# A change to a kernel

A Trainium2 kernel in raw Bass. Each change is traced through the code before it is run; then its result is given, and at the end why.

## The inputs

The reference program's inputs, by name, type and shape:

~~~text
x: float32 [32, 32, 256]
cond_2048: float32 [32, 256]
L0_cond_W_ih: float32 [256, 768]
L0_cond_W_hh: float32 [256, 768]
L0_cond_b_ih: float32 [768]
L0_cond_b_hh: float32 [768]
L0_ffn_w_router: float32 [256, 128]
L0_ffn_w_gate: float32 [256, 1024]
L0_ffn_w_up: float32 [256, 1024]
L0_ffn_w_down: float32 [128, 256]
L0_ffn_amplitudes: float32 [128, 8, 2]
L0_ffn_expert_scale: float32 [128]
L0_ffn_shared_w_gate: float32 [256, 256]
L0_ffn_shared_w_up: float32 [256, 256]
L0_ffn_shared_w_down: float32 [256, 256]
~~~

## The kernel

This version passes the check below. Parts that the changes do not touch are left out, as marked.

~~~python
from contextlib import ExitStack
import concourse.bass as bass
from concourse import mybir
F32 = mybir.dt.float32
F32R = mybir.dt.float32r
BF16 = mybir.dt.bfloat16
ALU = mybir.AluOpType
ACT = mybir.ActivationFunctionType
B, T, D = 32, 32, 256
P = 128
Q = 32
NJ = P // Q
FJ = D // NJ
KB = D // P
TC = P // B
NC = T // TC
E, K, I = 128, 8, 128
TOPK, EPS = 4, 1e-8
UW = 256
# ... lines 20 to 27 stand in the diff
    with ExitStack() as ctx:
        def sb(name, shape, dt=F32):
            return ctx.enter_context(nc.sbuf_tensor(name, shape, dt))
        def bank(name):
            return ctx.enter_context(nc.psum_tensor(name, [P, 512], F32))
        def sem(name):
            return ctx.enter_context(nc.semaphore(name))
        whh = sb("whh", [P, KB, 3 * D])
        wih = sb("wih", [P, KB, 3 * D])
        wraw = sb("wraw", [P, KB, WCOLS])
        whi = sb("whi", [P, KB, WCOLS], F32R)
        wlo = sb("wlo", [P, KB, WCOLS], F32R)
        draw = sb("draw", [P, 3, D])
        dhi_w = sb("dhi_w", [P, 3, D], F32R)
        dlo_w = sb("dlo_w", [P, 3, D], F32R)
        bi4 = sb("bi4", [NJ, 3, FJ])
        bh4 = sb("bh4", [NJ, 3, FJ])
        bsum = sb("bsum", [NJ, 3, 4 * FJ])
# ... lines 46 to 52 stand in the diff
        psum_k = sb("psum_k", [P, 1])
        prec = sb("prec", [P, 1])
        scale_e = sb("scale_e", [P, 1])
        mix = sb("mix", [P, K])
        xj = sb("xj", [P, T, FJ])
# ... lines 58 to 63 stand in the diff
        hTlo = sb("hTlo", [P, 2, KB, TC, B], F32R)
        hhalf = sb("hhalf", [P, FJ])
        trz = sb("trz", [P, 2 * FJ])
        m = sb("m", [P, FJ])
        pre = sb("pre", [P, FJ])
        sc_mul = sb("sc_mul", [P, FJ, 2])
        sc_add = sb("sc_add", [P, FJ, 2])
        sc_out = sb("sc_out", [P, FJ, 2])
        th = sb("th", [P, 2, UW])
        p1 = sb("p1", [P, 2, UW])
        q = sb("q", [P, 2, K * I])
        shared = sb("shared", [P, 2, 2 * I])
        lx = sb("lx", [P, E + TOPK])
        v8 = sb("v8", [P, 8])
        keys = sb("keys", [P, 8])
        negmax = sb("negmax", [P, 1])
# ... lines 80 to 87 left out
        coef = sb("coef", [P, 2, K])
        qc = sb("qc", [P, K * I])
        half = sb("half", [P, 4 * I])
        quarter = sb("quarter", [P, 2 * I])
        mixed = sb("mixed", [P, I])
        dhi = sb("dhi", [P, 3, P], F32R)
        dlo = sb("dlo", [P, 3, P], F32R)
        ot = sb("ot", [P, 2, D])
        gates = [bank("gates0"), bank("gates1")]
        unit_bank = [bank(f"unit{n}") for n in range(NB)]
# ... lines 98 to 105 stand in the diff
        ld_mix = sem("ld_mix")
        ld_unit = [sem(f"ld_unit{u}") for u in range(NU)]
# ... lines 108 to 113 stand in the diff
        x_turned = sem("x_turned")
        w_hi = sem("w_hi")
        w_lo = sem("w_lo")
        gates_ready = sem("gates_ready")
        rz_ready = sem("rz_ready")
# ... lines 119 to 121 left out
        blend_ready = sem("blend_ready")
# ... lines 123 to 127 left out
        logits_ready = sem("logits_ready")
        unit_ready = sem("unit_ready")
        th_ready = sem("th_ready")
        p1_ready = sem("p1_ready")
        q_ready = sem("q_ready")
        topk_step = sem("topk_step")
# ... lines 134 to 137 left out
        coef_ready = sem("coef_ready")
        pool_mix = sem("pool_mix")
        turned_ready = sem("turned_ready")
        dhi_ready = sem("dhi_ready")
        dlo_ready = sem("dlo_ready")
# ... lines 143 to 188 stand in the diff
        def _(pool):
            pool.memset(pick[:, :, :], 0.0).then_inc(const_ready, 1)
            pool.memset(bias3[:, :], 0.0).then_inc(const_ready, 1)
            pool.memset(ident[:, :], 0.0).then_inc(const_ready, 1)
# ... lines 193 to 204 stand in the diff
                c, k = t // TC, t % TC
                pool.wait_ge(hT_ready, t + 2)
                if k == 0 and c >= 2:
                    pool.wait_ge(unit_ready, NU * (c - 1))
                pool.tensor_copy(hThi[:, c % 2, :, k, :], hT[:, c % 2, :, k, :]).then_inc(hThi_ready, 1)
                pool.wait_ge(hThi_ready, t + 1)
                pool.tensor_tensor(hTlo[:, c % 2, :, k, :], hT[:, c % 2, :, k, :],
                                   hThi[:, c % 2, :, k, :].bitcast(F32), ALU.subtract).then_inc(hTlo_ready, 1)
            def mix_basis(p):
                pool.wait_ge(coef_ready, p + 1)
                pool.wait_ge(q_ready, NU * p + NU - 1)
                pool.tensor_tensor(qc[:, :].rearrange("p (k i) -> p k i", k=K),
                                   q[:, p % 2, :].rearrange("p (k i) -> p k i", k=K),
                                   coef[:, p % 2, :].rearrange("p (k o) -> p k o", o=1).to_broadcast([P, K, I]),
                                   ALU.mult).then_inc(pool_mix, 1)
                pool.wait_ge(pool_mix, 4 * p + 1)
                pool.tensor_tensor(half[:, :], qc[:, 0:4 * I], qc[:, 4 * I:8 * I], ALU.add).then_inc(pool_mix, 1)
                pool.wait_ge(pool_mix, 4 * p + 2)
                pool.tensor_tensor(quarter[:, :], half[:, 0:2 * I], half[:, 2 * I:4 * I], ALU.add)\
                    .then_inc(pool_mix, 1)
                pool.wait_ge(pool_mix, 4 * p + 3)
                if p >= 1:
# ... lines 227 to 259 stand in the diff
                act.wait_ge(ld_down, 32)
                act.activation(dhi_w[:, :, :], draw[:, :, :], ACT.Copy).then_inc(w_hi, 1)
            def tanh_gate(n):
                act.wait_ge(unit_ready, n + 1)
                if n >= 2:
# ... lines 265 to 272 stand in the diff
                act.wait_ge(emT_turned, p + 1)
                act.activation(emT[:, :], route[:, EMT], ACT.Copy).then_inc(emT_ready, 1)
            def hi_turned(p):
                act.wait_ge(turned_ready, p + 1)
                if p >= 1:
                    act.wait_ge(down_ready, p)
                act.activation(dhi[:, :, :], turned[:, 0:3 * P].rearrange("p (a b) -> p a b", a=3), ACT.Copy)\
                    .then_inc(dhi_ready, 1)
            def slot(c, k):
                p = c - 1
                if c == 0:
                    if k == 1:
                        hi_router()
                        hi_unit(0)
                    if k == 2:
                        hi_unit(1)
                        hi_unit(2)
# ... lines 290 to 324 stand in the diff
                g = gates[t % 2]
                for j in range(NJ):
                    pe.matmul(g[Q * j:Q * (j + 1), 0:4 * FJ], pick[0:2 * Q + NJ, j, :], bias3[0:2 * Q + NJ, :],
                              start=True, stop=False, skip_group_check=True)
                for s in range(KB):
                    for j in range(NJ):
# ... lines 331 to 336 stand in the diff
                for s in range(KB):
                    for j in range(NJ):
                        st = hT0[:, B * s:B * (s + 1)] if t == 0 else hT[:, (t - 1) // TC % 2, s, (t - 1) % TC, :]
                        last = pe.matmul(g[Q * j:Q * (j + 1), HN:HN + 3 * FJ], st,
                                         whh[:, s, :].rearrange("p (g j c) -> p j g c", g=3, j=NJ)[:, j],
                                         start=False, stop=(s == KB - 1), skip_group_check=True)
                last.then_inc(gates_ready, 1)
            def three(dst, p, cols, blocks):
                for s in blocks:
                    for n, (st, w) in enumerate(((hThi, whi), (hThi, wlo), (hTlo, whi))):
                        last = pe.matmul(dst, st[:, p % 2, s, :, :].rearrange("p t b -> p (t b)"), w[:, s, cols],
                                         start=(s == 0 and n == 0), stop=(s == KB - 1 and n == 2))
                return last
            def logits(p):
                pe.wait_ge(hTlo_ready, TC * (p + 1))
                if p == 0:
                    pe.wait_ge(w_lo, 1)
                else:
# ... lines 355 to 361 stand in the diff
                    pe.wait_ge(q_ready, n - NB + 1)
                last = three(unit_bank[n % NB][:, :], p, slice(2 * UW * u, 2 * UW * (u + 1)), blocks)
# ... lines 364 to 370 stand in the diff
                    pe.wait_ge(mix_step, 6)
                pe.wait_ge(emT_ready, p + 1)
# ... lines 373 to 383 stand in the diff
                if p >= 1:
                    pe.wait_ge(out_ready, p)
                for a in range(3):
                    for n, (st, w) in enumerate(((dhi, dhi_w), (dhi, dlo_w), (dlo, dhi_w))):
                        last = pe.matmul(down[:, 0:D], st[:, a, :], w[:, a, :],
                                         start=(a == 0 and n == 0), stop=(a == 2 and n == 2))
# ... lines 390 to 439 stand in the diff
                              ALU.add).then_inc(bias_step, 1)
            dve.tensor_copy(bsum[:, 0, IN:IN + FJ], bi4[:, 2, :]).then_inc(bias_step, 1)
            dve.wait_ge(bias_step, 3)
            for a in range(3):
                dve.tensor_copy(bpart[:, a, :], bsum[:, a, :]).then_inc(bias_step, 1)
                dve.wait_ge(bias_step, 4 + 3 * a)
                dve.tensor_copy(bias3[Q * a:Q * a + NJ, :], bpart[:, a, :]).then_inc(bias_step, 1)
                if a < 2:
# ... lines 448 to 458 stand in the diff
                dve.wait_ge(rz_ready, t + 1)
                dve.scalar_tensor_tensor(out=m[:, :], in0=trz[:, 0:FJ], scalar=1.0, in1=g[:, HN:HN + FJ],
# ... lines 461 to 472 stand in the diff
                                       sc_add[:, :, :].rearrange("p f a -> p (f a)"),
                                       0.0, ALU.mult, ALU.add).then_inc(h_ready, 1)
                dve.wait_ge(h_ready, t + 1)
                if k == 0 and c >= 2:
                    dve.wait_ge(hTlo_ready, TC * (c - 1))
                dve.transpose(hT[:, c % 2, :, k, :], sc_out[:, :, 1]).then_inc(hT_ready, 1)
                dve.tensor_scalar(hhalf[:, :], sc_out[:, :, 1], 0.5, None, ALU.mult).then_inc(hhalf_ready, 1)
            def lo_router():
                dve.wait_ge(w_hi, 1)
                dve.tensor_tensor(wlo[:, :, ROUTER:WCOLS], wraw[:, :, ROUTER:WCOLS],
                                  whi[:, :, ROUTER:WCOLS].bitcast(F32), ALU.subtract).then_inc(w_lo, 1)
# ... lines 484 to 492 left out
            def mixing_table():
                dve.wait_ge(ld_mix, 32)
                dve.tensor_tensor(amp2[:, :, :], amp[:, :, :], amp[:, :, :], ALU.mult).then_inc(mix_step, 1)
                dve.wait_ge(mix_step, 1)
                dve.tensor_tensor(pk[:, :], amp2[:, :, 0], amp2[:, :, 1], ALU.add).then_inc(mix_step, 1)
                dve.wait_ge(mix_step, 2)
                dve.tensor_reduce(psum_k[:, :], pk[:, :], mybir.AxisListType.X, ALU.add).then_inc(mix_step, 1)
                dve.wait_ge(mix_step, 3)
                dve.tensor_scalar(prec[:, :], psum_k[:, :], EPS, None, ALU.add).then_inc(mix_step, 1)
                dve.wait_ge(mix_step, 4)
                dve.reciprocal(prec[:, :], prec[:, :]).then_inc(mix_step, 1)
# ... lines 504 to 546 stand in the diff
                dve.tensor_scalar(coef[:, p % 2, :], route[:, COEF], rec[:, :], None, ALU.mult)\
                    .then_inc(coef_ready, 1)
            def lo_turned(p):
                dve.wait_ge(dhi_ready, p + 1)
                dve.tensor_tensor(dlo[:, :, :], turned[:, 0:3 * P].rearrange("p (a b) -> p a b", a=3),
                                  dhi[:, :, :].bitcast(F32), ALU.subtract).then_inc(dlo_ready, 1)
            def residual(p):
                dve.wait_ge(down_ready, p + 1)
                if p == 0:
                    dve.wait_ge(ld_xtok, 16 * TC)
                if p >= 2:
                    dve.wait_ge(stored[p % 2], 16 * TC * (p // 2))
# ... lines 559 to 570 stand in the diff
                        lo_unit(0)
                    if k == 2:
                        lo_unit(1)
                        lo_unit(2)
# ... lines 575 to 612 stand in the diff
_OUT = ((B, T, D), 'float32')
# ... lines 614 to 629 left out
~~~

## The check

Each version is built for the chip and then run in the instruction-level simulator with its race detector on. The run must end, and the outputs must be finite and agree with the reference within bounds. A version can fail by a data race, a semaphore race, a deadlock, NaN or inf, wrong values, a read of memory that it has not written, or a refusal by the build. The simulator fills memory that was never written with NaN and refuses most reads of bytes that still belong to an earlier tile.

## Change 1, to the kernel above

~~~diff
--- before.py
+++ after.py
@@ -20,8 +20,10 @@
 NU = K * I // UW + 1
 ROUTER = 2 * UW * NU
 WCOLS = ROUTER + E
+RING = 2
 NB = 3
 LOWEST, HIGHEST = -3.0e38, 3.0e38
+EARLY = 2
 HN, R, Z, IN = 0, FJ, 2 * FJ, 3 * FJ
 def build(nc, x, cond, w_ih, w_hh, b_ih, b_hh, w_router, w_gate, w_up, w_down, amplitudes, expert_scale,
           sw_gate, sw_up, sw_down, out):
@@ -46,7 +48,11 @@
         bpart = sb("bpart", [NJ, 3, 4 * FJ], BF16)
         bias3 = sb("bias3", [P, 4 * FJ], BF16)
         pick = sb("pick", [P, NJ, Q], BF16)
+        pick_tok = sb("pick_tok", [P, NJ, P], BF16)
         ident = sb("ident", [P, P])
+        ident_r = sb("ident_r", [P, P], F32R)
+        wih_hi = sb("wih_hi", [P, KB, 3 * D], F32R)
+        wih_lo = sb("wih_lo", [P, KB, 3 * D], F32R)
         amp = sb("amp", [P, K, 2])
         amp2 = sb("amp2", [P, K, 2])
         pk = sb("pk", [P, K])
@@ -58,6 +64,11 @@
         xT = sb("xT", [P, T, FJ])
         xtok = sb("xtok", [P, NC, D])
         h0 = sb("h0", [P, FJ])
+        x_hi = sb("x_hi", [P, 2, KB, B, TC], F32R)
+        x_lo = sb("x_lo", [P, 2, KB, B, TC], F32R)
+        gi_raw = sb("gi_raw", [P, NJ, 4 * FJ])
+        gi_halves = sb("gi_halves", [P, 2, NJ, 2, 4 * FJ], F32R)
+        gi = sb("gi", [P, RING, TC, 2, 4 * FJ], F32R)
         hT0 = sb("hT0", [P, FJ])
         hT = sb("hT", [P, 2, KB, TC, B])
         hThi = sb("hThi", [P, 2, KB, TC, B], F32R)
@@ -98,8 +109,12 @@
         route = bank("route")
         turned = bank("turned")
         down = bank("down")
+        gi_bank = [turned, down]
         LOGITS, EMT, COEF = slice(0, E), slice(E, 2 * E), slice(2 * E, 2 * E + K)
-        ld_rec = sem("ld_rec")
+        ld_bias = sem("ld_bias")
+        ld_wih = sem("ld_wih")
+        ld_whh = sem("ld_whh")
+        ld_h0 = sem("ld_h0")
         ld_x0 = sem("ld_x0")
         ld_x1 = sem("ld_x1")
         ld_xtok = sem("ld_xtok")
@@ -108,6 +123,18 @@
         ld_router = sem("ld_router")
         ld_down = sem("ld_down")
         const_ready = sem("const_ready")
+        ident_ready = sem("ident_ready")
+        wih_split = sem("wih_split")
+        xhi_ready = sem("xhi_ready")
+        xlo_ready = sem("xlo_ready")
+        gi_psum = sem("gi_psum")
+        gi_copied = sem("gi_copied")
+        gi_hi = sem("gi_hi")
+        gi_lo = sem("gi_lo")
+        gi_loaded = [sem(f"gi_loaded{n}") for n in range(RING)]
+        omz_ready = sem("omz_ready")
+        lx_ready = sem("lx_ready")
+        tail_mix = sem("tail_mix")
         whh_scaled = sem("whh_scaled")
         bias_step = sem("bias_step")
         mix_step = sem("mix_step")
@@ -143,46 +170,68 @@
         down_ready = sem("down_ready")
         out_ready = sem("out_ready")
         stored = [sem("stored0"), sem("stored1")]
-        TOPK_STEPS = 8
+        TOPK_STEPS = 7
         SPLITS = NU + 2
         block = ctx.enter_context(nc.Block())
-        def rows(w, j):
-            return w[FJ * j:FJ * (j + 1), :].rearrange("(s c) n -> c s n", s=KB)
+        def rows(w, s):
+            return w.rearrange("(j s c) n -> s j c n", j=NJ, s=KB)[s]
+        def gi_slot(n):
+            return [(0, 2 * n - 2), (0, 2 * n - 2)] if n <= EARLY else [(n - EARLY, 0), (n - EARLY, 1)]
+        def gi_due(c, k):
+            return [(n, a) for n in range(1, NC) for a in range(2) if gi_slot(n)[a] == (c, k)]
+        def xprep_slot(n):
+            return (0, 1) if n == 2 else (n - EARLY - 1, 3)
+        def after(c, k):
+            return (c, k - 1) if k else (c - 1, TC - 1)
+        def unit_order(p):
+            return list(range(NU)) if p < NC - 1 else [NU - 1] + list(range(NU - 1))
         @block.sync
         def _(sp):
             for j in range(NJ):
-                quad = slice(Q * j, Q * (j + 1))
-                sp.dma_start(xj[quad, 0:TC, :], x[:, 0:TC, FJ * j:FJ * (j + 1)]).then_inc(ld_x0, 16)
-                src = rows(w_ih, j)
-                sp.dma_start(wih[quad, :, :], src).then_inc(ld_rec, 16)
+                sp.dma_start(xj[Q * j:Q * (j + 1), 0:2 * TC, :], x[:, 0:2 * TC, FJ * j:FJ * (j + 1)])\
+                    .then_inc(ld_x0, 16)
+            for s in range(KB):
+                sp.dma_start(wih[:, s, :], rows(w_ih, s)).then_inc(ld_wih, 16)
+            for s in range(KB):
+                sp.dma_start(whh[:, s, 0:D], rows(w_hh, s)[:, :, 2 * D:3 * D]).then_inc(ld_whh, 16)
+                sp.dma_start(whh[:, s, D:3 * D], rows(w_hh, s)[:, :, 0:2 * D]).then_inc(ld_whh, 16)
             for j in range(NJ):
-                quad = slice(Q * j, Q * (j + 1))
-                src = rows(w_hh, j)
-                sp.dma_start(whh[quad, :, 0:D], src[:, :, 2 * D:3 * D]).then_inc(ld_rec, 16)
-                sp.dma_start(whh[quad, :, D:3 * D], src[:, :, 0:2 * D]).then_inc(ld_rec, 16)
-            for j in range(NJ):
-                quad = slice(Q * j, Q * (j + 1))
-                sp.dma_start(xj[quad, TC:T, :], x[:, TC:T, FJ * j:FJ * (j + 1)]).then_inc(ld_x1, 16)
-            for j in range(NJ):
-                sp.dma_start(wraw[Q * j:Q * (j + 1), :, ROUTER:WCOLS], rows(w_router, j)).then_inc(ld_router, 16)
+                sp.dma_start(xj[Q * j:Q * (j + 1), 2 * TC:T, :], x[:, 2 * TC:T, FJ * j:FJ * (j + 1)])\
+                    .then_inc(ld_x1, 16)
+            for s in range(KB):
+                sp.dma_start(wraw[:, s, ROUTER:WCOLS], rows(w_router, s)).then_inc(ld_router, 16)
             for u in range(NU):
                 g, up, at = (w_gate, w_up, UW * u) if u < NU - 1 else (sw_gate, sw_up, 0)
-                for j in range(NJ):
-                    quad = slice(Q * j, Q * (j + 1))
-                    c0 = 2 * UW * u
-                    sp.dma_start(wraw[quad, :, c0:c0 + UW], rows(g, j)[:, :, at:at + UW]).then_inc(ld_unit[u], 16)
-                    sp.dma_start(wraw[quad, :, c0 + UW:c0 + 2 * UW], rows(up, j)[:, :, at:at + UW])\
+                c0 = 2 * UW * u
+                for s in range(KB):
+                    sp.dma_start(wraw[:, s, c0:c0 + UW], rows(g, s)[:, :, at:at + UW]).then_inc(ld_unit[u], 16)
+                    sp.dma_start(wraw[:, s, c0 + UW:c0 + 2 * UW], rows(up, s)[:, :, at:at + UW])\
                         .then_inc(ld_unit[u], 16)
             sp.dma_start(draw[:, 0, :], w_down).then_inc(ld_down, 16)
             sp.dma_start(draw[:, 1:3, :], sw_down.rearrange("(s p) n -> p s n", p=P)).then_inc(ld_down, 16)
             for t in range(TC):
                 sp.dma_start(xtok[Q * t:Q * (t + 1), :, :],
                              x.rearrange("b (c t) d -> t b c d", t=TC)[t]).then_inc(ld_xtok, 16)
-            for p in range(NC):
+            def relayout(n):
+                sp.wait_ge(gi_lo, 2 * n)
+                if n > RING:
+                    sp.wait_ge(gates_ready, TC * (n - RING + 1))
+                for j in range(NJ):
+                    sp.dma_start(gi[Q * j:Q * (j + 1), (n - 1) % RING].bitcast(F32)
+                                 .rearrange("b t a n -> b t (a n)"),
+                                 gi_halves[:, n % 2, j].bitcast(F32).rearrange("p a n -> p (a n)"))\
+                        .then_inc(gi_loaded[(n - 1) % RING], 16)
+            def store(p):
                 sp.wait_ge(out_ready, p + 1)
                 for t in range(TC):
                     sp.dma_start(out[:, TC * p + t, :], ot[Q * t:Q * (t + 1), p % 2, :])\
                         .then_inc(stored[p % 2], 16)
+            for n in range(1, RING + 2):
+                relayout(n)
+            for p in range(NC):
+                if RING + 2 + p < NC:
+                    relayout(RING + 2 + p)
+                store(p)
             for parity in range(2):
                 sp.wait_ge(stored[parity], 16 * TC * (NC // 2))
         @block.gpsimd
@@ -193,12 +242,14 @@
             pool.memset(sc_mul[:, :, :], 0.0).then_inc(const_ready, 1)
             pool.memset(lx[:, E:E + TOPK], LOWEST).then_inc(const_ready, 1)
             pool.memset(keys[:, TOPK:8], LOWEST).then_inc(const_ready, 1)
-            pool.wait_ge(const_ready, 3)
+            pool.memset(pick_tok[:, :, :], 0.0).then_inc(const_ready, 1)
+            pool.wait_ge(const_ready, 7)
             for a in range(3):
-                pool.affine_select(out=pick[:, :, :], in_=pick[:, :, :], compare_op=ALU.not_equal, fill=1.0,
-                                   base=-Q * a, pattern=[[-1, NJ], [0, Q]], channel_multiplier=1)\
-                    .then_inc(const_ready, 1)
-                pool.wait_ge(const_ready, 7 + a)
+                for which, width in ((pick, Q), (pick_tok, P)):
+                    pool.affine_select(out=which[:, :, :], in_=which[:, :, :], compare_op=ALU.not_equal, fill=1.0,
+                                       base=-Q * a, pattern=[[-1, NJ], [0, width]], channel_multiplier=1)\
+                        .then_inc(const_ready, 1)
+                pool.wait_ge(const_ready, 9 + 2 * a)
             pool.affine_select(out=ident[:, :], in_=ident[:, :], compare_op=ALU.not_equal, fill=1.0,
                                base=0, pattern=[[-1, P]], channel_multiplier=1).then_inc(const_ready, 1)
             def halves(t):
@@ -227,33 +278,80 @@
                     pool.wait_ge(turned_ready, p)
                 pool.tensor_tensor(mixed[:, :], quarter[:, 0:I], quarter[:, I:2 * I], ALU.add)\
                     .then_inc(pool_mix, 1)
-            for t in range(T):
-                halves(t)
-                if t % TC == 0 and t >= 2 * TC:
-                    mix_basis(t // TC - 2)
+            def lo_x(n):
+                pool.wait_ge(xhi_ready, n)
+                pool.tensor_tensor(x_lo[:, n % 2].rearrange("p s b t -> p t s b"),
+                                   xT[:, TC * n:TC * (n + 1), :].rearrange("p t (s b) -> p t s b", s=KB),
+                                   x_hi[:, n % 2].bitcast(F32).rearrange("p s b t -> p t s b"),
+                                   ALU.subtract).then_inc(xlo_ready, 1)
+            def lo_gi(n, a):
+                pool.wait_ge(gi_hi, 2 * (n - 1) + a + 1)
+                pool.tensor_tensor(gi_halves[:, n % 2, 2 * a:2 * a + 2, 1, :], gi_raw[:, 2 * a:2 * a + 2, :],
+                                   gi_halves[:, n % 2, 2 * a:2 * a + 2, 0, :].bitcast(F32),
+                                   ALU.subtract).then_inc(gi_lo, 1)
+            pool.wait_ge(wih_split, 1)
+            pool.tensor_tensor(wih_lo[:, 1, :], wih[:, 1, :], wih_hi[:, 1, :].bitcast(F32), ALU.subtract)\
+                .then_inc(wih_split, 1)
+            lo_x(1)
+            for c in range(NC):
+                for k in range(TC):
+                    halves(TC * c + k)
+                    for n, a in gi_due(*after(c, k)):
+                        lo_gi(n, a)
+                    for n in range(2, NC):
+                        if xprep_slot(n) == (c, k):
+                            lo_x(n)
+                    if k == 0 and c >= 2:
+                        mix_basis(c - 2)
             mix_basis(NC - 2)
-            mix_basis(NC - 1)
         @block.scalar
         def _(act):
             for name, dst in ((b_ih, bi4), (b_hh, bh4)):
-                act.dma_start(dst[:, :, :], name.rearrange("(g j c) -> j g c", g=3, j=NJ)).then_inc(ld_rec, 16)
+                act.dma_start(dst[:, :, :], name.rearrange("(g j c) -> j g c", g=3, j=NJ)).then_inc(ld_bias, 16)
             for j in range(NJ):
-                act.dma_start(h0[Q * j:Q * (j + 1), :], cond[:, FJ * j:FJ * (j + 1)]).then_inc(ld_x0, 16)
+                act.dma_start(h0[Q * j:Q * (j + 1), :], cond[:, FJ * j:FJ * (j + 1)]).then_inc(ld_h0, 16)
+            act.wait_ge(const_ready, 14)
+            act.activation(ident_r[:, :], ident[:, :], ACT.Copy).then_inc(ident_ready, 1)
+            act.wait_ge(ld_wih, 16 * KB)
+            act.activation(wih_hi[:, :, :], wih[:, :, :], ACT.Copy).then_inc(wih_split, 1)
+            def hi_x(n):
+                act.wait_ge(x_turned, 1 if n == 1 else 2)
+                if n >= 3:
+                    act.wait_ge(gi_psum, 2 * (n - 2))
+                act.activation(x_hi[:, n % 2].rearrange("p s b t -> p t s b"),
+                               xT[:, TC * n:TC * (n + 1), :].rearrange("p t (s b) -> p t s b", s=KB),
+                               ACT.Copy).then_inc(xhi_ready, 1)
+            hi_x(1)
+            act.wait_ge(ld_whh, 16 * 2 * KB)
+            act.activation(whh[:, :, 0:D], whh[:, :, 0:D], ACT.Copy, scale=0.5).then_inc(whh_scaled, 1)
             act.dma_start(amp[:, :, :], amplitudes).then_inc(ld_mix, 16)
             act.dma_start(scale_e[:, :], expert_scale.rearrange("(e o) -> e o", o=1)).then_inc(ld_mix, 16)
-            act.wait_ge(ld_rec, 16 * (3 * NJ + 2))
-            act.activation(whh[:, :, 0:D], whh[:, :, 0:D], ACT.Copy, scale=0.5).then_inc(whh_scaled, 1)
+            def evacuate_gi(n, a):
+                i = 2 * (n - 1) + a
+                act.wait_ge(gi_psum, i + 1)
+                if i >= 2:
+                    act.wait_ge(gi_lo, i - 1)
+                act.activation(gi_raw[:, 2 * a:2 * a + 2, :],
+                               gi_bank[a][:, :].rearrange("p (j n) -> p j n", j=2), ACT.Copy).then_inc(gi_copied, 1)
+                act.wait_ge(gi_copied, i + 1)
+                if n >= 3 and a == 0:
+                    act.wait_ge(gi_loaded[(n - 3) % RING], 16 * NJ * ((n - 3) // RING + 1))
+                act.activation(gi_halves[:, n % 2, 2 * a:2 * a + 2, 0, :], gi_raw[:, 2 * a:2 * a + 2, :],
+                               ACT.Copy).then_inc(gi_hi, 1)
             def tanh_rz(t):
                 act.wait_ge(gates_ready, t + 1)
                 act.activation(trz[:, :], gates[t % 2][:, R:R + 2 * FJ], ACT.Tanh, scale=0.5).then_inc(rz_ready, 1)
+                act.wait_ge(rz_ready, t + 1)
+                act.activation(sc_mul[:, :, 1], trz[:, FJ:2 * FJ], ACT.Copy, bias=0.5, scale=-0.5)\
+                    .then_inc(omz_ready, 1)
             def tanh_n(t):
                 act.wait_ge(pre_ready, t + 1)
                 act.activation(sc_add[:, :, 0], pre[:, :], ACT.Tanh).then_inc(n_ready, 1)
             def hi_router():
-                act.wait_ge(ld_router, 16 * NJ)
+                act.wait_ge(ld_router, 16 * KB)
                 act.activation(whi[:, :, ROUTER:WCOLS], wraw[:, :, ROUTER:WCOLS], ACT.Copy).then_inc(w_hi, 1)
             def hi_unit(u):
-                act.wait_ge(ld_unit[u], 16 * 2 * NJ)
+                act.wait_ge(ld_unit[u], 16 * 2 * KB)
                 cols = slice(2 * UW * u, 2 * UW * (u + 1))
                 act.activation(whi[:, :, cols], wraw[:, :, cols], ACT.Copy).then_inc(w_hi, 1)
             def hi_down():
@@ -265,8 +363,11 @@
                     act.wait_ge(p1_ready, n - 1)
                 act.activation(th[:, n % 2, :], unit_bank[n % NB][:, 0:UW], ACT.Tanh, scale=0.5)\
                     .then_inc(th_ready, 1)
+            def copy_logits(p):
+                act.wait_ge(logits_ready, p + 1)
+                act.activation(lx[:, 0:E], route[:, LOGITS], ACT.Copy).then_inc(lx_ready, 1)
             def softmax_exp(p):
-                act.wait_ge(topk_step, TOPK_STEPS * p + 4)
+                act.wait_ge(topk_step, TOPK_STEPS * p + 3)
                 act.activation(ex[:, :], lx[:, 0:E], ACT.Exp, bias=negmax[:, :], accum_out=exsum[:, :])\
                     .then_inc(ex_ready, 1)
             def copy_emT(p):
@@ -290,35 +391,45 @@
                     if k == 3:
                         hi_unit(3)
                         hi_unit(4)
-                    return
-                if k == 0:
+                elif k == 0:
+                    copy_logits(p)
                     if p >= 1:
                         tanh_gate(NU * p - 1)
-                    if p < NC:
-                        softmax_exp(p)
+                    softmax_exp(p)
                     if p == 0:
                         hi_down()
-                if k == 1 and p < NC:
+                elif k == 1:
                     tanh_gate(NU * p)
-                if k == 2:
-                    if p < NC:
-                        tanh_gate(NU * p + 1)
-                        copy_emT(p)
+                elif k == 2:
+                    tanh_gate(NU * p + 1)
+                    copy_emT(p)
                     if p >= 1:
                         hi_turned(p - 1)
-                if k == 3 and p < NC:
+                elif k == 3:
                     tanh_gate(NU * p + 2)
                     tanh_gate(NU * p + 3)
+                for n, a in gi_due(*after(c, k)):
+                    evacuate_gi(n, a)
+                for n in range(2, NC):
+                    if xprep_slot(n) == (c, k):
+                        hi_x(n)
             for c in range(NC):
                 for k in range(TC):
                     t = TC * c + k
                     tanh_rz(t)
                     tanh_n(t)
                     slot(c, k)
-            for k in range(TC):
-                slot(NC, k)
-            slot(NC + 1, 0)
-            slot(NC + 1, 2)
+            p = NC - 1
+            copy_logits(p)
+            tanh_gate(NU * p - 1)
+            softmax_exp(p)
+            tanh_gate(NU * p)
+            tanh_gate(NU * p + 1)
+            copy_emT(p)
+            hi_turned(p - 1)
+            for u in range(2, NU):
+                tanh_gate(NU * p + u)
+            hi_turned(p)
         @block.tensor
         def _(pe):
             def x_part(t):
@@ -331,6 +442,37 @@
                         pe.matmul(g[Q * j:Q * (j + 1), R:4 * FJ], xT[:, t, B * s:B * (s + 1)],
                                   wih[:, s, :].rearrange("p (g j c) -> p j g c", g=3, j=NJ)[:, j],
                                   start=False, stop=False, skip_group_check=True)
+            def gi_part(n, a):
+                dst = gi_bank[a]
+                i = 2 * (n - 1) + a
+                if i >= 2:
+                    pe.wait_ge(gi_copied, i - 1)
+                if n == 1 and a == 0:
+                    pe.wait_ge(wih_split, 3)
+                if a == 0:
+                    pe.wait_ge(xlo_ready, n)
+                if n - EARLY >= 3:
+                    if a == 0:
+                        pe.wait_ge(dlo_ready, n - EARLY - 2)
+                    else:
+                        pe.wait_ge(out_ready, n - EARLY - 2)
+                for j in range(2):
+                    pe.matmul(dst[:, 4 * FJ * j:4 * FJ * (j + 1)], pick_tok[0:2 * Q + NJ, 2 * a + j, :],
+                              bias3[0:2 * Q + NJ, :], start=(j == 0), stop=False, skip_group_check=True)
+                for s in range(KB):
+                    for st, w in ((x_hi, wih_hi), (x_hi, wih_lo), (x_lo, wih_hi)):
+                        last = pe.matmul(dst[:, :].rearrange("p (j n) -> p j n", j=2)[:, :, R:4 * FJ],
+                                         st[:, n % 2, s, :, :].rearrange("p b t -> p (b t)"),
+                                         w[:, s, :].rearrange("p (g j c) -> p j g c", g=3, j=NJ)[:, 2 * a:2 * a + 2],
+                                         start=False, stop=False, skip_group_check=True)
+                last.then_inc(gi_psum, 1)
+            def inject(t):
+                n = t // TC
+                if t % TC == 0:
+                    pe.wait_ge(gi_loaded[(n - 1) % RING], 16 * NJ * ((n - 1) // RING + 1))
+                for a in range(2):
+                    pe.matmul(gates[t % 2][:, 0:4 * FJ], ident_r[:, :], gi[:, (n - 1) % RING, t % TC, a, :],
+                              start=(a == 0), stop=False, skip_group_check=True)
             def h_part(t):
                 pe.wait_ge(hT_ready, t + 1)
                 g = gates[t % 2]
@@ -355,7 +497,8 @@
                     pe.wait_ge(coef_ready, p)
                 three(route[:, LOGITS], p, slice(ROUTER, WCOLS), range(KB)).then_inc(logits_ready, 1)
             def unit(n, blocks):
-                p, u = n // NU, n % NU
+                p = n // NU
+                u = unit_order(p)[n % NU]
                 if p == 0:
                     pe.wait_ge(w_lo, u + 2)
                 if n >= NB and 0 in blocks:
@@ -364,7 +507,7 @@
                 if KB - 1 in blocks:
                     last.then_inc(unit_ready, 1)
             def turn_em(p):
-                pe.wait_ge(topk_step, TOPK_STEPS * p + 6)
+                pe.wait_ge(topk_step, TOPK_STEPS * p + 5)
                 pe.transpose(route[:, EMT], em[:, :], ident[:, :]).then_inc(emT_turned, 1)
             def coefficients(p):
                 if p == 0:
@@ -373,11 +516,20 @@
                 pe.matmul(route[:, COEF], emT[:, :], mix[:, :], start=True, stop=True).then_inc(coef_psum, 1)
             def turn_hidden(p):
                 pe.wait_ge(q_ready, NU * (p + 1))
-                pe.wait_ge(pool_mix, 4 * (p + 1))
+                if p < NC - 1:
+                    pe.wait_ge(pool_mix, 4 * (p + 1))
+                else:
+                    pe.wait_ge(tail_mix, K + 1)
+                n = p + 2 + EARLY
+                if n < NC:
+                    pe.wait_ge(gi_copied, 2 * (n - 1) + 1)
                 pe.transpose(turned[:, 0:P], mixed[:, :], ident[:, :])
                 pe.transpose(turned[:, P:2 * P], shared[:, p % 2, 0:P], ident[:, :])
                 pe.transpose(turned[:, 2 * P:3 * P], shared[:, p % 2, P:2 * P], ident[:, :]).then_inc(turned_ready, 1)
             def project(p):
+                n = p + 2 + EARLY
+                if n < NC:
+                    pe.wait_ge(gi_copied, 2 * n)
                 if p == 0:
                     pe.wait_ge(w_lo, SPLITS)
                 pe.wait_ge(dlo_ready, p + 1)
@@ -390,50 +542,58 @@
                 last.then_inc(down_ready, 1)
             def filler(c, k):
                 p = c - 1
-                if p < 0:
-                    return
-                live = p < NC
-                if k == 0 and live:
-                    logits(p)
-                    unit(NU * p, range(KB))
-                if k == 1 and live:
-                    unit(NU * p + 1, range(KB))
-                    unit(NU * p + 2, [0])
-                if k == 2:
-                    if live:
+                if p >= 0:
+                    if k == 0:
+                        logits(p)
+                        unit(NU * p, range(KB))
+                    if k == 1:
+                        unit(NU * p + 1, range(KB))
+                        unit(NU * p + 2, [0])
+                    if k == 2:
                         turn_em(p)
-                    if p >= 1:
-                        turn_hidden(p - 1)
-                    if live:
+                        if p >= 1:
+                            turn_hidden(p - 1)
                         unit(NU * p + 2, [1])
                         unit(NU * p + 3, range(KB))
                         coefficients(p)
-                if k == 3:
-                    if p >= 1:
-                        project(p - 1)
-                    if live:
+                    if k == 3:
+                        if p >= 1:
+                            project(p - 1)
                         unit(NU * p + 4, range(KB))
-            pe.wait_ge(const_ready, 10)
+                for n, a in gi_due(c, k):
+                    gi_part(n, a)
+            pe.wait_ge(const_ready, 14)
             pe.wait_ge(bias_step, 11)
             pe.wait_ge(x_turned, 1)
+            pe.wait_ge(ld_wih, 16 * KB)
             x_part(0)
+            pe.wait_ge(ident_ready, 1)
             pe.wait_ge(whh_scaled, 1)
             for c in range(NC):
                 for k in range(TC):
                     t = TC * c + k
                     h_part(t)
-                    if t + 1 < T:
-                        if t + 1 == TC:
-                            pe.wait_ge(x_turned, 2)
+                    if t + 1 < TC:
                         x_part(t + 1)
+                    elif t + 1 < T:
+                        inject(t + 1)
                     filler(c, k)
-            for k in range(TC):
-                filler(NC, k)
-            filler(NC + 1, 2)
-            filler(NC + 1, 3)
+            p = NC - 1
+            logits(p)
+            unit(NU * p, range(KB))
+            unit(NU * p + 1, range(KB))
+            turn_em(p)
+            unit(NU * p + 2, range(KB))
+            coefficients(p)
+            turn_hidden(p - 1)
+            unit(NU * p + 3, range(KB))
+            project(p - 1)
+            unit(NU * p + 4, range(KB))
+            turn_hidden(p)
+            project(p)
         @block.vector
         def _(dve):
-            dve.wait_ge(ld_rec, 16 * (3 * NJ + 2))
+            dve.wait_ge(ld_bias, 32)
             dve.wait_ge(const_ready, 6)
             dve.tensor_scalar(bsum[:, 0, HN:HN + FJ], bh4[:, 2, :], 0.5, None, ALU.mult).then_inc(bias_step, 1)
             dve.tensor_tensor(bsum[:, 0, R:R + 2 * FJ].rearrange("j (g c) -> j g c", g=2), bi4[:, 0:2, :], bh4[:, 0:2, :],
@@ -448,11 +608,15 @@
                     dve.tensor_tensor(bsum[:, a + 1, :], bsum[:, a, :], bpart[:, a, :], ALU.subtract)\
                         .then_inc(bias_step, 1)
                     dve.wait_ge(bias_step, 6 + 3 * a)
-            dve.wait_ge(ld_x0, 16 * 2 * NJ)
+            dve.wait_ge(ld_x0, 16 * NJ)
+            dve.transpose(xT[:, 0:2 * TC, :].rearrange("p t f -> p (t f)"),
+                          xj[:, 0:2 * TC, :].rearrange("p t f -> p (t f)")).then_inc(x_turned, 1)
+            dve.wait_ge(ld_h0, 16 * NJ)
             dve.transpose(hT0[:, :], h0[:, :]).then_inc(hT_ready, 1)
             dve.tensor_scalar(hhalf[:, :], h0[:, :], 0.5, None, ALU.mult).then_inc(hhalf_ready, 1)
-            dve.transpose(xT[:, 0:TC, :].rearrange("p t f -> p (t f)"),
-                          xj[:, 0:TC, :].rearrange("p t f -> p (t f)")).then_inc(x_turned, 1)
+            dve.wait_ge(wih_split, 1)
+            dve.tensor_tensor(wih_lo[:, 0, :], wih[:, 0, :], wih_hi[:, 0, :].bitcast(F32), ALU.subtract)\
+                .then_inc(wih_split, 1)
             def gru_step(t):
                 c, k = t // TC, t % TC
                 g = gates[t % 2]
@@ -461,12 +625,10 @@
                                          op0=ALU.add, op1=ALU.mult).then_inc(m_ready, 1)
                 dve.wait_ge(m_ready, t + 1)
                 dve.tensor_tensor(pre[:, :], m[:, :], g[:, IN:IN + FJ], ALU.add).then_inc(pre_ready, 1)
-                dve.tensor_scalar(sc_mul[:, :, 1], trz[:, FJ:2 * FJ], -0.5, 0.5, ALU.mult, ALU.add)\
-                    .then_inc(blend_ready, 1)
                 dve.wait_ge(hhalf_ready, t + 1)
                 dve.scalar_tensor_tensor(out=sc_add[:, :, 1], in0=trz[:, FJ:2 * FJ], scalar=1.0, in1=hhalf[:, :],
                                          op0=ALU.add, op1=ALU.mult).then_inc(blend_ready, 1)
-                dve.wait_ge(blend_ready, 2 * (t + 1))
+                dve.wait_ge(blend_ready, t + 1)
                 dve.wait_ge(n_ready, t + 1)
                 dve.tensor_tensor_scan(sc_out[:, :, :].rearrange("p f a -> p (f a)"),
                                        sc_mul[:, :, :].rearrange("p f a -> p (f a)"),
@@ -504,43 +666,56 @@
                 dve.wait_ge(mix_step, 5)
                 dve.tensor_scalar(mix[:, :], pk[:, :], prec[:, :], scale_e[:, :], ALU.mult, ALU.mult)\
                     .then_inc(mix_step, 1)
-            def gated(n):
-                p, u = n // NU, n % NU
-                ub = unit_bank[n % NB]
+            def gated_p1(n):
                 dve.wait_ge(th_ready, n + 1)
                 if n >= 2:
                     dve.wait_ge(q_ready, n - 1)
-                dve.scalar_tensor_tensor(out=p1[:, n % 2, :], in0=th[:, n % 2, :], scalar=1.0, in1=ub[:, 0:UW],
-                                         op0=ALU.add, op1=ALU.mult).then_inc(p1_ready, 1)
+                dve.scalar_tensor_tensor(out=p1[:, n % 2, :], in0=th[:, n % 2, :], scalar=1.0,
+                                         in1=unit_bank[n % NB][:, 0:UW], op0=ALU.add, op1=ALU.mult)\
+                    .then_inc(p1_ready, 1)
+            def gated_q(n):
+                p = n // NU
+                u = unit_order(p)[n % NU]
                 dve.wait_ge(p1_ready, n + 1)
-                if u == 0 and p >= 2:
+                if n % NU == 0 and p >= 2:
                     dve.wait_ge(pool_mix, 4 * (p - 2) + 1)
                 dst = q[:, p % 2, UW * u:UW * (u + 1)] if u < NU - 1 else shared[:, p % 2, :]
-                dve.scalar_tensor_tensor(out=dst, in0=p1[:, n % 2, :], scalar=0.5, in1=ub[:, UW:2 * UW],
+                dve.scalar_tensor_tensor(out=dst, in0=p1[:, n % 2, :], scalar=0.5, in1=unit_bank[n % NB][:, UW:2 * UW],
                                          op0=ALU.mult, op1=ALU.mult).then_inc(q_ready, 1)
+            def topk_max(p):
+                dve.wait_ge(lx_ready, p + 1)
+                dve.max(v8[:, :], lx[:, 0:E]).then_inc(topk_step, 1)
+            def topk_keys(p):
+                dve.wait_ge(topk_step, TOPK_STEPS * p + 1)
+                dve.tensor_scalar(negmax[:, :], v8[:, 0:1], -1.0, None, ALU.mult).then_inc(topk_step, 1)
+                dve.tensor_copy(keys[:, 0:TOPK], v8[:, 0:TOPK]).then_inc(topk_step, 1)
             def topk_mark(p):
-                s = TOPK_STEPS * p
-                dve.wait_ge(logits_ready, p + 1)
-                dve.tensor_copy(lx[:, 0:E], route[:, LOGITS]).then_inc(topk_step, 1)
-                dve.wait_ge(topk_step, s + 1)
-                dve.max(v8[:, :], lx[:, 0:E]).then_inc(topk_step, 1)
-                dve.wait_ge(topk_step, s + 2)
-                dve.tensor_copy(keys[:, 0:TOPK], v8[:, 0:TOPK]).then_inc(topk_step, 1)
-                dve.tensor_scalar(negmax[:, :], v8[:, 0:1], -1.0, None, ALU.mult).then_inc(topk_step, 1)
-                dve.wait_ge(topk_step, s + 3)
+                dve.wait_ge(topk_step, TOPK_STEPS * p + 3)
                 dve.match_replace(out=marked[:, :], in_to_replace=keys[:, :], in_values=lx[:, :],
                                   imm_value=HIGHEST).then_inc(topk_step, 1)
-            def topk_weights(p):
-                s = TOPK_STEPS * p
-                dve.wait_ge(topk_step, s + 5)
+            def topk_em(p):
+                dve.wait_ge(topk_step, TOPK_STEPS * p + 4)
                 dve.wait_ge(ex_ready, p + 1)
                 dve.scalar_tensor_tensor(out=em[:, :], in0=marked[:, 0:E], scalar=HIGHEST, in1=ex[:, :],
                                          op0=ALU.is_equal, op1=ALU.mult, accum_out=sum4[:, :]).then_inc(topk_step, 1)
-                dve.wait_ge(topk_step, s + 6)
+            def topk_den(p):
+                dve.wait_ge(topk_step, TOPK_STEPS * p + 5)
                 dve.scalar_tensor_tensor(out=den[:, :], in0=exsum[:, :], scalar=EPS, in1=sum4[:, :],
                                          op0=ALU.mult, op1=ALU.add).then_inc(topk_step, 1)
-                dve.wait_ge(topk_step, s + 7)
+            def topk_rec(p):
+                dve.wait_ge(topk_step, TOPK_STEPS * p + 6)
                 dve.reciprocal(rec[:, :], den[:, :]).then_inc(topk_step, 1)
+            def mix_pair(u):
+                p = NC - 1
+                for k in (2 * u, 2 * u + 1):
+                    qk, ck = q[:, p % 2, I * k:I * (k + 1)], coef[:, p % 2, k:k + 1]
+                    if k == 0:
+                        dve.wait_ge(coef_ready, NC)
+                        dve.wait_ge(turned_ready, NC - 1)
+                        dve.memset(mixed[:, :], 0.0).then_inc(tail_mix, 1)
+                    dve.wait_ge(tail_mix, k + 1)
+                    dve.scalar_tensor_tensor(out=mixed[:, :], in0=qk, scalar=ck, in1=mixed[:, :],
+                                             op0=ALU.mult, op1=ALU.add).then_inc(tail_mix, 1)
             def scale_coefficients(p):
                 dve.wait_ge(topk_step, TOPK_STEPS * (p + 1))
                 dve.wait_ge(coef_psum, p + 1)
@@ -559,12 +734,11 @@
                 dve.tensor_tensor(ot[:, p % 2, :], down[:, 0:D], xtok[:, p, :], ALU.add).then_inc(out_ready, 1)
             def slot(c, k):
                 p = c - 1
-                live = 0 <= p < NC
                 if c == 0:
                     if k == 0:
                         dve.wait_ge(ld_x1, 16 * NJ)
-                        dve.transpose(xT[:, TC:T, :].rearrange("p t f -> p (t f)"),
-                                      xj[:, TC:T, :].rearrange("p t f -> p (t f)")).then_inc(x_turned, 1)
+                        dve.transpose(xT[:, 2 * TC:T, :].rearrange("p t f -> p (t f)"),
+                                      xj[:, 2 * TC:T, :].rearrange("p t f -> p (t f)")).then_inc(x_turned, 1)
                         mixing_table()
                     if k == 1:
                         lo_router()
@@ -575,38 +749,67 @@
                     if k == 3:
                         lo_unit(3)
                         lo_unit(4)
-                    return
-                if k == 0:
+                elif k == 0:
+                    topk_max(p)
                     if p >= 1:
-                        gated(NU * p - 1)
-                    if live:
-                        topk_mark(p)
+                        gated_p1(NU * p - 1)
+                    topk_keys(p)
+                    if p >= 1:
+                        gated_q(NU * p - 1)
+                    topk_mark(p)
                     if p == 0:
                         lo_down()
-                if k == 1 and live:
-                    topk_weights(p)
-                    gated(NU * p)
-                if k == 2:
-                    if live:
-                        gated(NU * p + 1)
-                        scale_coefficients(p)
+                elif k == 1:
+                    topk_em(p)
+                    gated_p1(NU * p)
+                    topk_den(p)
+                    gated_q(NU * p)
+                    topk_rec(p)
+                elif k == 2:
+                    gated_p1(NU * p + 1)
                     if p >= 1:
                         lo_turned(p - 1)
-                if k == 3:
-                    if live:
-                        gated(NU * p + 2)
-                        gated(NU * p + 3)
+                    gated_q(NU * p + 1)
+                    scale_coefficients(p)
+                elif k == 3:
+                    gated_p1(NU * p + 2)
+                    gated_p1(NU * p + 3)
+                    gated_q(NU * p + 2)
+                    gated_q(NU * p + 3)
                     if p >= 1:
                         residual(p - 1)
             for c in range(NC):
                 for k in range(TC):
                     gru_step(TC * c + k)
                     slot(c, k)
-            for k in range(TC):
-                slot(NC, k)
-            slot(NC + 1, 0)
-            slot(NC + 1, 2)
-            slot(NC + 1, 3)
+            p = NC - 1
+            topk_max(p)
+            gated_p1(NU * p - 1)
+            topk_keys(p)
+            gated_q(NU * p - 1)
+            topk_mark(p)
+            gated_p1(NU * p)
+            topk_em(p)
+            gated_q(NU * p)
+            topk_den(p)
+            gated_p1(NU * p + 1)
+            topk_rec(p)
+            gated_q(NU * p + 1)
+            scale_coefficients(p)
+            lo_turned(p - 1)
+            gated_p1(NU * p + 2)
+            gated_q(NU * p + 2)
+            mix_pair(0)
+            mix_pair(1)
+            gated_p1(NU * p + 3)
+            gated_q(NU * p + 3)
+            residual(p - 1)
+            mix_pair(2)
+            gated_p1(NU * p + 4)
+            gated_q(NU * p + 4)
+            mix_pair(3)
+            lo_turned(p)
+            residual(p)
 _INS = ['x', 'cond_2048', 'L0_cond_W_ih', 'L0_cond_W_hh', 'L0_cond_b_ih', 'L0_cond_b_hh', 'L0_ffn_w_router',
         'L0_ffn_w_gate', 'L0_ffn_w_up', 'L0_ffn_w_down', 'L0_ffn_amplitudes', 'L0_ffn_expert_scale',
         'L0_ffn_shared_w_gate', 'L0_ffn_shared_w_up', 'L0_ffn_shared_w_down']
~~~

### Trace

1. The diff, hunk by hunk.
- Constants: RING = 2, EARLY = 2.
- Buffers: pick_tok, ident_r, wih_hi/lo, x_hi/x_lo (2 slots), gi_raw, gi_halves (2 slots), gi (RING slots). gi_bank aliases banks turned and down.
- Semaphores: ld_rec splits into ld_bias, ld_wih, ld_whh, ld_h0. wih_split, xhi/xlo_ready, gi_psum, gi_copied, gi_hi, gi_lo, gi_loaded[2], omz_ready, lx_ready, tail_mix and ident_ready are new. TOPK_STEPS goes from 8 to 7.
- Sync: loads by s rather than j; relayout DMAs; store order.
- Pool: pick_tok, lo_x, lo_gi; the last mix_basis leaves.
- Scalar: hi_x, evacuate_gi, omz, copy_logits, straight tail.
- PE: gi_part, inject, new waits, straight tail.
- Vector: xT split at 2*TC, p1/q halves, mix_pair, tail.

2. Sizes: TC = 4, NC = 8, FJ = 64, NB = 3, NU = 1024/256+1 = 5. Added bytes per partition: pick_tok 4*128*2 = 1024; ident_r 512; wih_hi and wih_lo 2*768*4 = 6144 each; x_hi and x_lo 2*2*32*4*4 = 2048 each; gi_raw 4*256*4 = 4096; gi_halves 2*4*2*256*4 = 16384; gi 2*4*2*256*4 = 16384. That is 54784.
Older: whh, wih 12288; WCOLS = 2560+128 = 2688, so wraw, whi, wlo are 21504 each, 64512; draw, dhi_w, dlo_w 9216; xj, xT 32*64*4 = 8192 each, 16384; xtok 8192; bsum 3072; bpart 1536; bias3 512; pick 256; ident 512; hT 2048 with hThi and hTlo, 6144; th, p1 2048 each; q 8192; shared 2048; qc 4096; half 2048; quarter 1024; mixed 512; dhi, dlo 3072; ot 2048; small ones about 8 KiB. The old sum is near 145 KiB; with 53.5 KiB it is near 198 KiB, and the Trainium skill's SBUF page gives about 208 KiB usable. The margin is above 5 KiB.

3. Constants count. Memsets: pick, bias3, ident, sc_mul, lx, keys, pick_tok make 7; six selects make 13; ident 14. Waits 7, 9+2a (9, 11, 13) and 14 agree. Vector waits const_ready 6 before writing bias3. Does 6 mean all first six? Pool is strict FIFO by the Trainium skill, but its cores differ; completions of memsets on one engine increment in order, and the old form waited for the same 6 among increments that could run past it. bias3 is the second, so its completion is included. Selects issue after a wait on 7, so no later increment confuses it except the seventh, which follows in order.

4. Loads. rows(w, s) rearranges "(j s c) n -> s j c n" and takes [s], giving [4, 32, n], into wih[:, s, :], [128, 768]. Old: partition Q*j+c, block s, row FJ*j+32s+c. The new source walks j, c, matching partition order; shapes differ as [4,32,N] against [128,N]. Is that refused? The element counts are equal, and xtok's existing load also writes [32, NC, D] from matched dims only, so the printed lines give no precedent. The `stored` DMAs also match shapes. In relayout the destination is [32, 4, 512] and the source [128, 512], again differing. DMA walks either side by its own pattern, so this is left as a residual doubt.

5. Relayout mapping. gi_bank[a] rows come from st "p b t -> p (b t)", token row 4b+t. gi destination partition Q*j+b, [b, t, (a n)], source partition 4b+t at gi_halves[:, n%2, j], (a n) = 512. Order b, t agrees. "(a n)" merges contiguous dims: gi [.., TC, 2, 256] fine. The destination's dim 0 is partition b; later dims are inside the row. Legal.

6. gi slots. gi_slot(1) = (0,0) twice; n=2: (0,2) twice; n=3: (1,0),(1,1); n=7: (5,0),(5,1). gi_part(1,a) at t=0 filler. PE waits wih_split 3: scalar, vector s=0, Pool s=1. xlo_ready 1: Pool lo_x(1) after xhi 1. All precede the loops. Vector waits wih_split 1 in its preamble, Pool likewise; either may see 2 early, but only after scalar's increment. Bias: start on j=0 clears the bank; j=1's columns find clear bits and overwrite; correct by the PSUM page of the Trainium skill. Columns 0:64 (HN) hold only bias. The three-dim dst [:, :, R:256] is 2*192 = 384 columns, and w [g j c -> j g c] sliced two j gives [128,2,3,64]: dst dims (2,192) against moving (2,3,64), equal count; the existing x_part writes 192 flat from (3,64), the same style.

7. evacuate_gi(1,·) is due at after(c,k) == (0,0). Scalar's call at slot (c,k) tests gi_due(after(c,k)), after(0,1) = (0,0): so at scalar slot (0,1), Pool step 1 too. For n=2: after(0,3) = (0,2). For n=3: after(1,1) = (1,0), after(1,2) = (1,1).
Sp relayout(1) waits gi_lo 2, then PE's inject(4) waits gi_loaded[0] 64 at the end of step t=3. Scalar evacuates at its slot (0,1), after hi_router and hi_unit(0), before t=2. No cycle: gi_part(1) needs nothing later.
PE gi_part(2,0) at c=0,k=2: i=2 waits gi_copied 1; scalar slot (0,1) done. xlo_ready 2: hi_x(2) at xprep_slot (0,1), x_turned 2 done by vector at slot (0,0); Pool lo_x(2) at (0,1) after lo_gi. Pool lo_gi(1,a) waits gi_hi. Scalar evacuate i=2 waits gi_lo 1. Fine.
n=3: xprep (0,3); hi_x(3) waits gi_psum 2, done. gi_part(3,0) at (1,0): gi_copied 3; from scalar's (0,3). evacuate(3,0) at scalar (1,1) waits gi_loaded[0] 64, relayout(1), done.

8. Ring. relayout(3) waits gates_ready 4*2 = 8: h_part(4..7) done, which are chunk 1's injects. PE inject(12) needs gi_loaded[0] 128, at t=11; gates 8 arrive at t=7; gi_lo 6 at Pool (1,2). Fine. relayout(4) comes after in the sp loop p=0 (RING+2+0 = 4), then store(0), whose out_ready 1 is residual(0) at vector (2,3). relayout(4): gi_lo 8 at (2,2); gates_ready 12. Inject(16) at t=15. relayout(5) after store(0): out_ready 1 at t=11; then gi_lo 10 (3,2), gates 16; needed at t=19. relayout(7) after store(2), out_ready 3 at (4,3); needed at t=27. No cycle.
Does gi_loaded mix increments? relayout(3)'s DMAs on sem 0 start after gates 8, after inject(4) waited on 64. The inject wait at 64 is thereby ordered. The evacuate waits: n=3 waits gi_loaded[0] 64, on scalar, before gi_hi 5 which relayout(3) needs. Fine. n=5 waits 128 likewise; n=4 waits gi_loaded[1] 64.

9. Shared banks. gi_part(n,a) on turned and down: n>=5 waits dlo_ready n-4 or out_ready n-4. gi_part(5,0) at PE (3,0): dlo_ready 1 from lo_turned(0), vector (2,2). turn_hidden(0) at PE (2,2) waits n=4: gi_copied 7; gi_part(4,0) at (2,0), scalar evacuation i=6 at slot (2,1). project(0) at (2,3) waits gi_copied 8, scalar (2,2). But scalar slot (2,2) order: tanh_gate, copy_emT, hi_turned(0), then evacuate(4,1). hi_turned needs turn_hidden(0), which needs gi_copied 7 only. gi_part(4,1) at PE (2,1). No cycle. gi_part(5,1) at (3,1) waits out_ready 1 from vector (2,3). Does dlo_ready 1 cover scalar's read of turned? dlo follows dhi_ready. Chunk 3's gi(3) with n-EARLY = 1: no hidden use yet; gi_copied covers.
Is turned read by evacuate while PE writes? gi_psum waits. After n=7 (5,·): turn_hidden(3) at (5,2), n=6+... p+4 = 7 waits 13. turn_hidden(4) at (6,2): turned earlier read by hi/lo_turned(3); dhi waits dlo through project(3). Fine.

10. omz: scalar writes sc_mul[:, :, 1] after rz_ready; vector's scan of step t-1 must have read it. gates_ready t+1 needs hT_ready t+1, after h_ready t. The scan waits n_ready, and scalar's omz completes before tanh_n in order on a strict FIFO; does the detector accept same-engine completion order? n_ready's increment follows on the in-order engine. The memset of sc_mul is const_ready 4, seen through PE's 14. Trz's rewrite: vector's reads of trz come before its scan, and omz's read before tanh_n's n_ready, which the scan waits for; tanh_rz(t+1) waits gates_ready t+2, which follows that scan through hT_ready.
blend_ready wait t+1 matches one increment per step.

11. Topk: steps max 1, negmax 2, keys 3, match 4, em 5, den 6, rec 7. Softmax waits +3, PE em +5, scale 7(p+1). copy_logits overwrites lx: previous ex and match_replace readers. logits(p) waits coef_ready p, after topk steps, and logits_ready follows. Good. The rewrites of v8 and keys on vector stand behind the same chain, through lx_ready.
PSUM route bank: copy_logits reads while PE next writes EMT: turn_em waits topk, after lx. Good. unit waits q_ready.

12. Tail: unit_order(7) = [4,0,1,2,3]; PE, gated_q follow it. mix_pair(0) needs q unit 0,1 = n=35+1,35+2: called after gated_q(NU*p+2); its q reads on the same vector engine follow without a q_ready wait. tail_mix wait for k=0 is 1; for k=1 2.. end 9 = K+1. Does something wait on q_ready? gated_q writes q with increment q_ready; mix_pair(0) reads blocks of unit 1 written by gated_q(37) immediately before, with memset between and waits on coef_ready, turned_ready, tail_mix 1. tail_mix 1 comes from the memset, later in the same queue, so its completion implies the write's completion on the FIFO engine. mix_pair(1) reads units 2,3 k range: k=2,3, columns 256:512 = unit 1, so written by gated_q(37), while mix_pair(0) reads unit 0. Good. mix_pair(2): k=4,5 = unit 2, gated_q(38), residual between, and tail_mix 5 was incremented by mix_pair(1), before gated_q(38). Is residual(6) between: down_ready 7 does not imply gated_q(38) done. gated_q(38) is followed by residual(6) tensor_tensor, then the read. The Vector page says one intervening op removes staleness. mix_pair(3): k=6,7 = unit 3, n=39; gated_q(39) is the instruction just before its scalar_tensor_tensor, and the wait is `tail_mix, k + 1` = 7, incremented by k=5, before gated_q(39). Nothing waits on q_ready 40 in Vector.

13. The question is whether program order closes that. The Vector page says DRAIN does not make a same-engine read-after-write safe, and the kernel waits on the same engine everywhere else (p1_ready before gated_q). gated_q(39) waits p1_ready 40, then writes q[:, 1, 768:1024]; the next instruction reads q[:, 1, 768:896] with a wait met long before. That is an unordered pair.
Correction to step 12's k=4 pair: it also lacks a semaphore, with one op between. coef is covered by coef_ready 8.

14. Remaining: mixed read by turn_hidden(6) before memset: turned_ready 7 covers; Pool's write of mixed(6) precedes through pool_mix. PE turn_hidden(7) waits q_ready 40 and tail_mix 9. Tail deadlock: project(6) needs dlo 7, before unit 39, and vector residual(6) comes after gated_q(38); PE unit 38 precedes project. No cycle.

15. Weighing: synchronisation elsewhere closes. The mix_pair(3) read behind gated_q(39) is certain on every schedule and is forecast to be reported as a race; the mix_pair(2) read is its lesser twin. The residual doubt is the DMA shape mismatch of step 4.

Verdict before the run: it fails with a data race (chance of passing: 22 in 100).

### Result

The version failed with a data race.

~~~text
RaceCondition: Single-core race (core 0)
READ(q) without proper synchronization with prior op WRITE(q) which is DVE instruction #381, but this READ is only synchronized with DVE instructions through #380.
Prior Instruction I-2843 : DVE TensorScalarPtr wait:S[p1_ready]>=39 out=[dt.float32@q_set+1536:[[2048, 128], [1, 256]]] in=[dt.float32@p1_set:[[512, 128], [1, 256]], 0.5, dt.float32@unit2_set+256:[[512, 128], [1, 256]]] op0=AluOpType.mult reverse0=False op1=AluOpType.mult reverse1=False apply_transpose=False is_tensor_scalar_addr=False is_scalar_tensor_tensor=True is_tensor_tensor_scan=False negate_second_output=False  update:S[q_ready]++1
Current Instruction I-2848 : DVE TensorScalarPtr wait:S[tail_mix]>=5 out=[dt.float32@mixed_set:[[128, 128], [1, 128]]] in=[dt.float32@q_set+1536:[[2048, 128], [1, 128]], dt.float32@coef_set+12:[[16, 128], [1, 1]], dt.float32@mixed_set:[[128, 128], [1, 128]]] op0=AluOpType.mult reverse0=False op1=AluOpType.add reverse1=False apply_transpose=False is_tensor_scalar_addr=False is_scalar_tensor_tensor=True is_tensor_tensor_scan=False negate_second_output=False  update:S[tail_mix]++1
~~~

## Trying a fix

Steps 12 and 13 found this fault. I-2843 is `gated_q(38)`, writing unit 2 (`q_set+1536`); I-2848 is `mix_pair(2)` at `k = 4`, whose `tail_mix` wait for 5 predates that write. Each `mix_pair(u)`, including the twin `mix_pair(3)`, needs `q_ready` at `NU * p + u + 2`.

~~~diff
--- before.py
+++ after.py
@@ -708,4 +708,5 @@
             def mix_pair(u):
                 p = NC - 1
+                dve.wait_ge(q_ready, NU * p + u + 2)
                 for k in (2 * u, 2 * u + 1):
                     qk, ck = q[:, p % 2, I * k:I * (k + 1)], coef[:, p % 2, k:k + 1]
~~~

With `unit_order(7)` equal to [4, 0, 1, 2, 3], unit u is written by `gated_q(36 + u)`, so the four waits ask for 37, 38, 39 and 40. Each increment comes from an instruction already queued on the same engine, so no cycle arises, and the next increment is issued after the wait. No space is added. The run had reached the tail before it stopped; what remains open is the last chunk's ordering and the compared values. Chance of passing: 90 in 100.

The patched version passed the check.

The pass confirms that the waits close both late pairs; one wait serves all four calls, so no run tested them apart. It cures the fault and keeps the tail's mixing on Vector. "Each `mix_pair(u)` ... needs" is false: `mix_pair(0)` and `mix_pair(1)` were ordered already by `tail_mix` 1 and 3, raised after `gated_q(37)`, so their waits are spare. "The next increment is issued after the wait" is false for `mix_pair(0)`: its wait for 37 stands behind `gated_q(37)`, which raises `q_ready` to 38. That is safe, because this increment is ordered after the ones that the wait counts. Harm on a chip stays open, as the patched version was not run on one.

## Why change 1 failed

The deciding rule is the message's: queue order does not order a Vector read after an earlier Vector write. The Trainium skill's Vector page agrees. Before the change the last chunk was mixed on Pool, behind `pool.wait_ge(q_ready, NU * p + NU - 1)`.

Chip harm is unclear for the first pair: the page measured stale data, but says one intervening DVE op removes it, and `residual(6)` stands between. At k = 6 nothing does; that read takes the first 128 of 256 columns, while the page measured the tail.

The trace in hindsight. Step 13 decided it, with the correction that the k = 4 pair also lacks a semaphore.

Step 12 rightly quoted the page that one intervening op removes staleness, but that does not close the pair for the checker, which requires a wait or an explicit drain. Step 12's "mix_pair(0) needs q unit 0,1" and "mix_pair(0) reads blocks of unit 1" are wrong: it reads only unit 0, from `gated_q(36)`, as the step later says. The words "units 2,3" for `mix_pair(1)` are a slip for k = 2 and 3, which are unit 1, as the same sentence goes on to say. Step 15 made mix_pair(2) the "lesser twin"; it is the pair that the message names.

Step 2's "near 145 KiB" is false: its listed old items give 149760 bytes, plus 54784 is 204544, and its own 8 KiB makes about 207.8 KiB, not 198; the margin was not "above 5 KiB".

Step 1 lists `ld_h0` as split from `ld_rec`; the `h0` loads were counted on `ld_x0` before, so it comes out of that one.

That this version reached simulation settles the space and step 4's DMA shapes. The patched version's pass bears out steps 14 and 15 that no other fault was left for the check.

To carry over. When work moves onto the engine that produces its input, check each read for an explicit drain behind the producing write, or for a wait that cannot be met before that write is done: on its own increment, on that of a later compute instruction on that queue, or on one from another engine that is ordered after either; a chain semaphore last raised before the write does not cover it.
